# A change to a kernel

A Trainium2 kernel in raw Bass. Each change is traced through the code before it is run; then its result is given, and at the end why.

## The inputs

From the reference program:

~~~python
kernel_name = 'mk_perceiver_d1_seqx_r4_ab7ae9'
~~~

The reference program's inputs, by name, type and shape:

~~~text
x: float32 [1, 128, 256]
ctx_1024: float32 [1, 12544, 256]
L0_xattn_W: float32 [256, 256]
L0_xattn_b: float32 [256]
L0_attn_proj_w: float32 [256, 768]
L0_attn_proj_b: float32 [768]
L0_attn_filter_time: float32 [2, 1, 512, 256]
L0_ffn_norm_g: float32 [256]
L0_ffn_norm_b: float32 [256]
L0_ffn_slot_g: float32 [256]
L0_ffn_slot_b: float32 [256]
L0_ffn_scale: float32 [1]
L0_ffn_slot_embeds: float32 [16, 64, 256]
L0_ffn_Wg: float32 [16, 256, 512]
L0_ffn_bg: float32 [16, 512]
L0_ffn_Wu: float32 [16, 256, 512]
L0_ffn_bu: float32 [16, 512]
L0_ffn_Wd: float32 [16, 512, 256]
L0_ffn_bd: float32 [16, 256]
~~~

## The kernel

This version passes the check below. Parts that the changes do not touch are left out, as marked.

~~~python
import concourse.bass as bass
from concourse import mybir
from contextlib import ExitStack
def perceiver_kernel(nc, x, ctx_in, xattn_W, proj_w, proj_b, filter_time, norm_g, norm_b,
                     scale, slot_embeds, Wg, Wu, Wd, biases, columns, tables, out):
    fp32 = mybir.dt.float32
    fp32r = mybir.dt.float32r
    ALU = mybir.AluOpType
    ACT = mybir.ActivationFunctionType
    AX = mybir.AxisListType
    P = 128
    D = x.shape[2]
    DK = D // P
    KEYS = ctx_in.shape[1]
    TILES = KEYS // P
    GT = 4
    GROUPS = -(-TILES // GT)
    LAST = GROUPS - 1
    LAST_T = TILES - LAST * GT
    RING = 4
    LOOPS = (GROUPS - 5) // RING
    FIRST = 3
    ORDER = filter_time.shape[0]
    E, SL = slot_embeds.shape[0], slot_embeds.shape[1]
    F = Wg.shape[2]
    FC = F // P
    PAIRS = E * SL // P
    SLOTS = E * SL
    WSLOTS = 6
    EARLY = 2
    BSLOTS = 3
    PIECES = ((0, 1), (1, 4), (4, 8))
    FEED = 2 * EARLY
    EPS = 1e-5
    BIG = 3.0e38
    def tiles_of(g):
        return LAST_T if g == LAST else GT
    st = ExitStack()
    with st:
        def sem(name):
            return st.enter_context(nc.semaphore(name))
        def sb(name, shape, dt=fp32, where=st):
            return where.enter_context(nc.sbuf_tensor(name, shape, dt))
        bank = [st.enter_context(nc.psum_tensor(f"bank{i}", [P, 512], fp32)) for i in range(8)]
# ... lines 45 to 56 left out
        neg_half = sb("neg_half", [P, PAIRS])
        zero = sb("zero", [P, 1])
        col = sb("col", [P, 5, DK])
        scale_b = sb("scale_b", [P, 1])
# ... lines 61 to 65 left out
        O = sb("O", [P, D + 2])
# ... lines 67 to 96 left out
        WW = sb("WW", [P, DK, D + 1], fp32, pre)
# ... lines 98 to 145 left out
        dve_n = sem("dve_n")
        const_set = sem("const_set")
        var_rdy, rstd_rdy = sem("var_rdy"), sem("rstd_rdy")
        idle_set = sem("idle_set")
        xh_rdy, xhT_ps, xhT_rdy = sem("xh_rdy"), sem("xhT_ps"), sem("xhT_rdy")
        WW_ps, WW_rdy = sem("WW_ps"), sem("WW_rdy")
# ... lines 152 to 168 left out
        z_rdy, zT_ps, xn_rdy, xnT_rdy = sem("z_rdy"), sem("zT_ps"), sem("xn_rdy"), sem("xnT_rdy")
        L_ps, L_rdy, LT_ps, LT_rdy = sem("L_ps"), sem("L_rdy"), sem("LT_ps"), sem("LT_rdy")
        cmax_rdy, dexp_rdy = sem("cmax_rdy"), sem("dexp_rdy")
        disp_ps, disp_rdy, disphi_rdy = sem("disp_ps"), sem("disp_rdy"), sem("disphi_rdy")
        xnhi_rdy, xnlo_rdy = sem("xnhi_rdy"), sem("xnlo_rdy")
        sq_set, diag_rdy, shift_ps, dsum_ps = sem("sq_set"), sem("diag_rdy"), sem("shift_ps"), sem("dsum_ps")
        slots_ps, slots_rdy = sem("slots_ps"), sem("slots_rdy")
        rmax_rdy, cexp_rdy = sem("rmax_rdy"), sem("cexp_rdy")
        combT_ps, combT_rdy = sem("combT_ps"), sem("combT_rdy")
        gate_ps, up_ps, gate_rdy, up_rdy = sem("gate_ps"), sem("up_ps"), sem("gate_rdy"), sem("up_rdy")
        gelu_rdy, hid_rdy, hidT_ps, hidT_rdy = (sem("gelu_rdy"), sem("hid_rdy"), sem("hidT_ps"),
                                                sem("hidT_rdy"))
        down_ps, eout_rdy, mix_ps, res_rdy = sem("down_ps"), sem("eout_rdy"), sem("mix_ps"), sem("res_rdy")
        ctx_v = ctx_in[0, :, :].rearrange("(p j) d -> p j d", p=P)
        def times(loop, static):
            return static if loop is None else loop * RING + static
        def twice(loop, static):
            return static if loop is None else loop * (2 * RING) + static
        def raw_count(loop, g):
            n = 16 * (g // RING + 1)
            return n if loop is None else loop * 16 + n
        def load_bias(eng, p):
            s = p % BSLOTS
            for a in range(2):
                eng.dma_start(bias[a * SL:(a + 1) * SL, s, :],
                              biases[2 * p + a:2 * p + a + 1, :].broadcast_to([SL, 2 * F + D])
                              ).then_inc(ld_bias[s], 16)
        def w_gu(slot, which, lo, hi):
            if slot < EARLY:
                return early_gu[:, which, 2 * slot + lo:2 * slot + hi, :, :]
            return late_gu[slot - EARLY][:, which, lo:hi, :, :]
        def w_d(slot, lo, hi):
            if slot < EARLY:
                return early_d[:, 2 * slot + lo:2 * slot + hi, :, :]
            return late_d[slot - EARLY][:, lo:hi, :, :]
        def load_hidden(eng, p):
            for i, w in enumerate((Wg, Wu)):
                eng.dma_start(w_gu(p % WSLOTS, i, 0, 2).rearrange("p e k f -> p (e k) f"),
                              w[2 * p:2 * p + 2, :, :].rearrange("e (k p) f -> p (e k) f", p=P)
                              ).then_inc(ld_wgu[p % WSLOTS], 16)
        def load_down(eng, p):
            eng.dma_start(w_d(p % WSLOTS, 0, 2).rearrange("p e c o -> p (e c) o"),
                          Wd[2 * p:2 * p + 2, :, :].rearrange("e (c p) o -> p (e c) o", p=P)
                          ).then_inc(ld_wd[p % WSLOTS], 16)
        XH_BANK = (4, (1, 3))
        Q_BANK = (3, 4)
        def transpose_xh(pe, n):
            if n == 0:
                pe.wait_ge(xh_rdy, 1)
                for k in range(DK):
                    last = nc.tensor.transpose(bank[XH_BANK[0]][:, k * P:(k + 1) * P], xh[:, k * P:(k + 1) * P], ident)
                last.then_inc(xhT_ps, 1)
            else:
                for k in range(DK):
                    pe.wait_ge(xh_rdy, k + 2)
                    nc.tensor.transpose(bank[XH_BANK[1][k]][:, 0:P], xh[:, k * P:(k + 1) * P], ident
                                        ).then_inc(xhT_ps, 1)
        def cols(h):
            return slice(h * P, (h + 1) * P)
        block = st.enter_context(nc.Block())
        @block.sync
        def _(sp):
            sp.dma_start(x_sb[:, :], x[0, :, :]).then_inc(ld_x, 16)
            sp.dma_start(W_sb[:, :, 0:D], xattn_W.rearrange("(k p) d -> p k d", p=P)).then_inc(ld_W, 16)
            def load_rows(g):
                sp.dma_start(raw[:, g % RING, 0:tiles_of(g), :], ctx_v[:, g * GT:g * GT + tiles_of(g), :]
                             ).then_inc(ld_raw[g % RING], 16)
            load_rows(0)
            sp.wait_ge(ld_W, 16)
            load_rows(1)
            load_rows(2)
            load_rows(3)
            sp.dma_start(se, slot_embeds.rearrange("(j a) s d -> (a s) j d", a=2)).then_inc(ld_se, 16)
            sp.dma_start(filt[:, :, :], filter_time[:, 0, 0:P, :].rearrange("o t d -> t o d")
                         ).then_inc(ld_filt, 16)
            sp.dma_start(tab[:, 1:5, :], tables[:, 1:5, :]).then_inc(ld_tab, 16)
            with sp.Fori(0, FEED) as n:
                for u in range(RING):
                    sp.wait_ge(score_ps, n * RING + (u + 1))
                    sp.wait_ge(clo_rdy, n * RING + (u + 1))
                    sp.dma_start(raw[:, u, :, :], ctx_v[:, bass.ds(n * (RING * GT) + (RING + u) * GT, GT), :]
                                 ).then_inc(ld_raw[u], 16)
                    if u < 2:
                        sp.dma_start(early_gu[:, u, bass.ds(n, 1), :, :].rearrange("p e k f -> p (e k) f"),
                                     (Wg, Wu)[u][bass.ds(n, 1), :, :].rearrange("e (k p) f -> p (e k) f", p=P)
                                     ).then_inc(ld_early, 16)
                    elif u == 2:
                        sp.dma_start(early_d[:, bass.ds(n, 1), :, :].rearrange("p e c o -> p (e c) o"),
                                     Wd[bass.ds(n, 1), :, :].rearrange("e (c p) o -> p (e c) o", p=P)
                                     ).then_inc(ld_early, 16)
            for g in range(RING * (FEED + 1), GROUPS):
                sp.wait_ge(score_ps, g - RING + 1)
                sp.wait_ge(clo_rdy, g - RING + 1)
                load_rows(g)
                if g == RING * (FEED + 1):
                    sp.dma_start(pw[:, :, :], proj_w.rearrange("(k p) e -> p k e", p=P)).then_inc(ld_pw, 16)
                    sp.dma_start(pb[:, :], proj_b.rearrange("(a n) -> a n", a=1).broadcast_to([P, 3 * D])
                                 ).then_inc(ld_pw, 16)
                if g == RING * (FEED + 1) + 1:
                    for i, v in enumerate((norm_g, norm_b)):
                        sp.dma_start(g_row[:, i, :], v.rearrange("(a n) -> a n", a=1).broadcast_to([P, D])
                                     ).then_inc(ld_row, 16)
            for p in range(BSLOTS):
                load_bias(sp, p)
            sp.wait_ge(clo_rdy, GROUPS)
            sp.wait_ge(score_ps, GROUPS)
            load_hidden(sp, EARLY)
            load_hidden(sp, EARLY + 1)
            sp.wait_ge(pv_ps, GROUPS)
            load_down(sp, EARLY)
            load_down(sp, EARLY + 1)
            for p in range(EARLY + 2, WSLOTS):
                if p == WSLOTS - 1:
                    sp.wait_ge(z_rdy, 1)
                load_hidden(sp, p)
                if p == WSLOTS - 1:
                    sp.wait_ge(L_ps, len(PIECES))
                load_down(sp, p)
            def reload_hidden(p):
                sp.wait_ge(up_ps, p - WSLOTS + 1)
                load_hidden(sp, p)
            def reload_down(p):
                sp.wait_ge(down_ps, p - WSLOTS + 1)
                load_down(sp, p)
            for p in range(WSLOTS, PAIRS):
                reload_hidden(p)
                reload_down(p)
            for h in range(2):
                sp.wait_ge(res_rdy, h + 1)
                sp.dma_start(out[0, :, cols(h)], x1[:, cols(h)]).then_inc(st_out, 16)
            sp.wait_ge(st_out, 32)
        LT_BANK = (6, 7, 1)
        L_BANK = (1, 4, 0)
        DISP_BANK = (None, 3, 0)
        SLOTS_AT = (((1, 0), (5, 0)), ((4, 0), (5, 0)), ((7, 0), (0, 0)))
        UP_BANK = (2, 0)
        SE_BANK = (6, 4, 2, 6)
        V_BANK, FREQ_BANK, CONV_BANK = (2, 0), (4, 1), (5, 3)
        MIX_BANK = (1, 5)
        LAST_T_BANK, LAST_DOWN_BANK = (3, 0), (4, 6)
        @block.tensor
        def _(pe):
            def keep_busy(n):
                for _ in range(n):
                    nc.tensor.transpose(bank[0][:, 0:P], ident, ident)
            pe.wait_ge(idle_set, 1)
            for _ in range(3):
                nc.tensor.matmul(bank[7][:, 0:D], O[:, 0:P], O[:, 0:D], start=True, stop=True)
            def square_W(d):
                for e in range(DK):
                    last = nc.tensor.matmul(bank[6 + d][:, 0:D + 1], W_sb[:, e, d * P:(d + 1) * P], W_sb[:, e, :],
                                            start=(e == 0), stop=(e == DK - 1))
                last.then_inc(WW_ps, 1)
            pe.wait_ge(ld_W, 16)
            pe.wait_ge(bcol_set, 1)
            square_W(0)
            pe.wait_ge(ld_ident, 16)
            transpose_xh(pe, 0)
            square_W(1)
            def spectrum(o):
                pe.wait_ge(ld_filt, 16)
                pe.wait_ge(ld_tab, 16)
                nc.tensor.matmul(bank[4 + o][:, 0:D], dft_s, filt[:, o, :], start=True, stop=True)
                nc.tensor.matmul(bank[4 + o][:, D:2 * D], dft_c, filt[:, o, :], start=True, stop=True
                                 ).then_inc(spec_ps, 1)
            def transpose_ctx(loop, g, slot, chunks=range(DK)):
                pe.wait_ge(ld_raw[slot], raw_count(loop, g))
                for h in chunks:
                    if loop is not None or g >= 1:
                        pe.wait_ge(cTlo_rdy, twice(loop, 2 * (g - 1) + h + 1))
                    for t in range(tiles_of(g) if loop is None else GT):
                        last = nc.tensor.transpose(bank[h][:, t * P:(t + 1) * P],
                                                   raw[:, slot, t, h * P:(h + 1) * P], ident)
                    last.then_inc(cT_ps, 1)
            def scores(loop, g, n):
                pe.wait_ge(cTlo_rdy, twice(loop, 2 * g + 2))
                if g == 0:
                    pe.wait_ge(q_rdy, DK)
                if g >= 2:
                    pe.wait_ge(negm_rdy, times(loop, g - 1))
                r = g % 2
                for h in range(DK):
                    nc.tensor.matmul(bank[2 + r][:, 0:n], q_hi[:, h, :], cT_hi[:, r, h, 0:n],
                                     start=(h == 0), stop=False)
                    nc.tensor.matmul(bank[2 + r][:, 0:n], q_hi[:, h, :], cT_lo[:, r, h, 0:n],
                                     start=False, stop=False)
                    last = nc.tensor.matmul(bank[2 + r][:, 0:n], q_lo[:, h, :], cT_hi[:, r, h, 0:n],
                                            start=False, stop=(h == DK - 1))
                last.then_inc(score_ps, 1)
            def transpose_prob(loop, g, nt):
                pe.wait_ge(prob_rdy, times(loop, g + 1))
                if g >= 2:
                    pe.wait_ge(pTlo_rdy, times(loop, g - 1))
                for t in range(nt):
                    last = nc.tensor.transpose(bank[4 + g % 2][:, t * P:(t + 1) * P],
                                               prob[:, g % 2, t * P:(t + 1) * P], ident)
                last.then_inc(pT_ps, 1)
            def weigh(loop, g, slot, nt):
                pe.wait_ge(pTlo_rdy, times(loop, g + 1))
                pe.wait_ge(clo_rdy, times(loop, g + 1))
                if g == 0:
                    pe.wait_ge(one_set, 1)
                if loop is not None or g >= 2:
                    pe.wait_ge(O_upd, times(loop, g - 1))
                r = g % 2
                for t in range(nt):
                    ph, pl = pT_hi[:, r, t * P:(t + 1) * P], pT_lo[:, r, t * P:(t + 1) * P]
                    nc.tensor.matmul(bank[6 + r][:, 0:D + 2], ph, c_hi[:, slot, t, :],
                                     start=(t == 0), stop=False)
                    nc.tensor.matmul(bank[6 + r][:, 0:D], ph, c_lo[:, slot, t, :],
                                     start=False, stop=False)
                    last = nc.tensor.matmul(bank[6 + r][:, 0:D + 2], pl, c_hi[:, slot, t, :],
                                            start=False, stop=(t == nt - 1))
                last.then_inc(pv_ps, 1)
            def step(loop, i):
                if i + 1 < GROUPS:
                    transpose_ctx(loop, i + 1, (i + 1) % RING)
                if i < GROUPS:
                    scores(loop, i, GT * P if loop is not None else tiles_of(i) * P)
                if 1 <= i <= GROUPS:
                    transpose_prob(loop, i - 1, GT if loop is not None else tiles_of(i - 1))
                if i >= 2:
                    weigh(loop, i - 2, (i - 2) % RING, GT if loop is not None else tiles_of(i - 2))
            transpose_ctx(None, 0, 0)
            pe.wait_ge(WW_rdy, DK)
            pe.wait_ge(xhT_rdy, 1)
            for d in range(DK):
                for k in range(DK):
                    last = nc.tensor.matmul(bank[Q_BANK[d]][:, 0:P], WW[:, k, d * P:(d + 1) * P],
                                            xhT[:, k, :], start=(k == 0), stop=(k == DK - 1))
                last.then_inc(q_ps, 1)
            transpose_ctx(None, 1, 1)
            pe.wait_ge(minus_set, 1)
            pe.wait_ge(bb_rdy, DK)
            for k in range(DK):
                nc.tensor.matmul(bank[5][:, 0:1], xhT[:, k, :], WW[:, k, D:D + 1], start=(k == 0), stop=False)
            for k in range(DK):
                last = nc.tensor.matmul(bank[5][:, 0:1], minus[:, :], bb[:, k:k + 1],
                                        start=False, stop=(k == DK - 1))
            last.then_inc(s0_ps, 1)
            scores(None, 0, GT * P)
            transpose_ctx(None, 2, 2)
            scores(None, 1, GT * P)
            transpose_ctx(None, 3, 3)
            transpose_prob(None, 0, GT)
            scores(None, 2, GT * P)
            transpose_prob(None, 1, GT)
            weigh(None, 0, 0, GT)
            with pe.Fori(0, LOOPS) as n:
                for u in range(RING):
                    step(n, FIRST + u)
            for i in range(FIRST + RING * LOOPS, GROUPS + 2):
                step(None, i)
            pe.wait_ge(pTlo_rdy, GROUPS)
            for o in range(ORDER):
                spectrum(o)
            keep_busy(1)
            transpose_xh(pe, 1)
            pe.wait_ge(ld_pw, 32)
            for k in range(DK):
                pe.wait_ge(xhT_rdy, k + 2)
                for h in range(2):
                    last = nc.tensor.matmul(bank[V_BANK[h]][:, 0:P], xhT[:, k, :], pw[:, k, cols(h)],
                                            start=(k == 0), stop=(k == DK - 1))
                    if k == DK - 1:
                        last.then_inc(proj_ps, 1)
            def project(lo, hi, b):
                for k in range(DK):
                    last = nc.tensor.matmul(bank[b][:, 0:hi - lo], xhT[:, k, :], pw[:, k, lo:hi],
                                            start=(k == 0), stop=(k == DK - 1))
                last.then_inc(proj_ps, 1)
            def transpose_slots(n):
                k, half = n // 2, n % 2
                pe.wait_ge(se_rdy, 4 * (half + 1))
                if n == 3:
                    pe.wait_ge(seT_rdy, 1)
                for j in range(4):
                    last = nc.tensor.transpose(bank[SE_BANK[n]][:, j * P:(j + 1) * P],
                                               se[:, 4 * half + j, k * P:(k + 1) * P], ident)
                last.then_inc(seT_ps, 1)
            project(D, 2 * D, 6)
            pe.wait_ge(spec_rdy, 2 * ORDER)
            for o in range(ORDER):
                for h in range(2):
                    pe.wait_ge(v_rdy, 2 * o + h + 1)
                    for i, dft in enumerate((dft_c, dft_s)):
                        last = nc.tensor.matmul(bank[FREQ_BANK[h]][:, cols(i)], dft, vbuf[:, o, cols(h)],
                                                start=True, stop=True)
                    last.then_inc(freq_ps, 1)
                if o == 0:
                    project(2 * D, 3 * D, 7)
                for h in range(2):
                    for i, inv in enumerate((inv_s, inv_c)):
# ... lines 462 to 476 left out
            def logits(n, chunks=range(DK)):
                lo, hi = PIECES[n]
                for k in chunks:
                    last = nc.tensor.matmul(bank[L_BANK[n]][:, 0:(hi - lo) * P], xnT[:, k, :],
                                            seT[:, k, lo * P:hi * P], start=(k == 0), stop=(k == DK - 1))
                if k == DK - 1:
                    last.then_inc(L_ps, 1)
            def transposed_logits():
                for k in range(DK):
                    last = nc.tensor.matmul(bank[LT_BANK[0]][:, 0:P], seT[:, k, 0:P], xnT[:, k, :],
                                            start=(k == 0), stop=(k == DK - 1))
                last.then_inc(LT_ps, 1)
            def first_logits():
                for k in range(DK):
                    nc.tensor.matmul(bank[3][:, 0:P], xnT[:, k, :], seT[:, k, 0:P], start=(k == 0), stop=False)
            def shift_logits():
                pe.wait_ge(sq_set, 1)
                pe.wait_ge(diag_rdy, 1)
                nc.tensor.matmul(bank[3][:, 0:P], ones_sq[:, :], diag[:, :], start=False, stop=True
                                 ).then_inc(shift_ps, 1)
            def dispatch_sums():
                nc.tensor.matmul(bank[2][:, 0:1], disp[:, 0:P], ones_sq[:, 0:1], start=True, stop=True
                                 ).then_inc(dsum_ps, 1)
            def first_logits_back():
                pe.wait_ge(LT_rdy, 1)
                nc.tensor.transpose(bank[L_BANK[0]][:, 0:P], dT[:, 0, :], ident).then_inc(L_ps, 1)
            def transpose_logits(n):
                lo, hi = PIECES[n]
                pe.wait_ge(L_rdy, n if n == 1 else len(PIECES))
                for c in range(lo, hi):
                    last = nc.tensor.transpose(bank[LT_BANK[n]][:, (c - lo) * P:(c - lo + 1) * P],
                                               comb[:, c * P:(c + 1) * P], ident)
                last.then_inc(LT_ps, 1)
            def transpose_dispatch(n):
                lo, hi = PIECES[n]
                pe.wait_ge(dexp_rdy, n)
                for c in range(lo, hi):
                    last = nc.tensor.transpose(bank[DISP_BANK[n]][:, (c - lo) * P:(c - lo + 1) * P],
                                               dT[:, c, :], ident)
                last.then_inc(disp_ps, 1)
            def gather(n):
# ... lines 518 to 520 left out
                for k in range(DK):
                    b, at = SLOTS_AT[n][k]
                    to, chunk, w = bank[b][:, at:at + (hi - lo) * P], slice(k * P, (k + 1) * P), (hi - lo) * P
                    if n == 0:
                        last = nc.tensor.matmul(to, xn[:, chunk], disp[:, 0:P], start=True, stop=True)
                    else:
                        pe.wait_ge(xnlo_rdy, 1)
                        nc.tensor.matmul(to, xn_hi[:, chunk], disp_hi[:, 0:w], start=True, stop=False)
                        nc.tensor.matmul(to, xn_hi[:, chunk], disp_lo[:, 0:w], start=False, stop=False)
                        last = nc.tensor.matmul(to, xn_lo[:, chunk], disp_hi[:, 0:w], start=False, stop=True)
                    last.then_inc(slots_ps, 1)
            def combine_transpose(half):
                pe.wait_ge(cexp_rdy, half + 1)
                if half == 1:
                    pe.wait_ge(combT_rdy, 1)
                for j in range(4):
                    c = 4 * half + j
                    last = nc.tensor.transpose(bank[5][:, j * P:(j + 1) * P], comb[:, c * P:(c + 1) * P], ident)
                last.then_inc(combT_ps, 1)
# ... lines 540 to 547 left out
            def hidden_of(p, which, b, done):
                s = p % WSLOTS
                if p < EARLY:
                    pe.wait_ge(ld_early, 16 * 3 * FEED)
                else:
                    pe.wait_ge(ld_wgu[s], 32)
                for k in range(DK):
                    for a in range(2):
                        last = nc.tensor.matmul(bank[b][a * SL:(a + 1) * SL, :],
                                                slotsT[:, k, p * P + a * SL:p * P + (a + 1) * SL],
                                                w_gu(s, which, a, a + 1)[:, 0, k, :], start=(k == 0), stop=(k == DK - 1))
                last.then_inc(done, 1)
# ... lines 560 to 589 left out
            def last_transpose():
                p = PAIRS - 1
                pe.wait_ge(hid_rdy, p + 1)
                pe.wait_ge(hidT_rdy, p)
                for half in range(2):
                    for c in (2 * half, 2 * half + 1):
                        last = nc.tensor.transpose(bank[LAST_T_BANK[half]][:, (c % 2) * P:(c % 2 + 1) * P],
                                                   hid[:, c * P:(c + 1) * P], ident)
                    last.then_inc(hidT_ps, 1)
            def hidden_transpose(p):
                pe.wait_ge(hid_rdy, p + 1)
                if p >= 1:
                    pe.wait_ge(hidT_rdy, p)
                for c in range(FC):
                    last = nc.tensor.transpose(bank[3][:, c * P:(c + 1) * P], hid[:, c * P:(c + 1) * P], ident)
                last.then_inc(hidT_ps, 1)
            def mix_of(p):
                pe.wait_ge(eout_rdy, p + 1)
                if p == 0:
                    pe.wait_ge(combT_rdy, 2)
                for h in range(2):
                    if p == PAIRS - 1:
                        pe.wait_ge(eout_rdy, p + 1 + h)
                    last = nc.tensor.matmul(bank[MIX_BANK[h]][:, 0:P], combT[:, p, :], eout[:, p % 2, cols(h)],
                                            start=(p == 0), stop=(p == PAIRS - 1))
                    if h == 1 or p == PAIRS - 1:
                        last.then_inc(mix_ps, 1)
# ... lines 617 to 657 left out
        def _(act):
            act.dma_start(col[:, :, :], columns).then_inc(ld_col, 16)
            act.dma_start(ident, tables[:, 0, :]).then_inc(ld_ident, 16)
            act.dma_start(scale_b[:, :], scale.rearrange("(a n) -> a n", a=1).broadcast_to([P, 1])
                          ).then_inc(ld_scale, 16)
            act.wait_ge(idle_set, 1)
            nc.scalar.activation(alpha[:, 0:1], O[:, 0:1], ACT.Exp)
            act.wait_ge(ld_col, 16)
# ... lines 666 to 670 left out
            def rows_hi(loop, g, slot, nt):
                act.wait_ge(ld_raw[slot], raw_count(loop, g))
                if loop is not None or g >= RING:
                    act.wait_ge(pv_ps, times(loop, g - RING + 1))
                nc.scalar.activation(c_hi[:, slot, nt // 2:nt, 0:D], raw[:, slot, nt // 2:nt, :], ACT.Copy
                                     ).then_inc(chi2_rdy, 1)
# ... lines 677 to 683 left out
                nc.scalar.activation(q_hi[:, k, :], bank[Q_BANK[k]][:, 0:P], ACT.Identity,
                                     bias=WW[:, k, D:D + 1]).then_inc(qhi_rdy, 1)
            def spectrum(o):
                act.wait_ge(spec_ps, o + 1)
                nc.scalar.activation(spec[:, o, 0:2, :].rearrange("p a d -> p (a d)"), bank[4 + o][:, :], ACT.Copy
                                     ).then_inc(spec_rdy, 1)
                nc.scalar.activation(spec[:, o, 2, :], bank[4 + o][:, 0:D], ACT.Copy, scale=-1.0
                                     ).then_inc(spec_rdy, 1)
            def ctx_hi(loop, g, n, chunks=range(DK)):
                for h in chunks:
                    act.wait_ge(cT_ps, twice(loop, 2 * g + h + 1))
                    if g >= 2:
                        act.wait_ge(score_ps, times(loop, g - 1))
                    nc.scalar.activation(cT_hi[:, g % 2, h, 0:n], bank[h][:, 0:n], ACT.Copy
                                         ).then_inc(cThi_rdy, 1)
            def prob_hi(loop, g, n):
                act.wait_ge(pT_ps, times(loop, g + 1))
                if g >= 2:
                    act.wait_ge(pv_ps, times(loop, g - 1))
                nc.scalar.activation(pT_hi[:, g % 2, 0:n], bank[4 + g % 2][:, 0:n], ACT.Copy
                                     ).then_inc(pThi_rdy, 1)
            def exps(loop, g, n):
                act.wait_ge(negm_rdy, times(loop, g + 1))
                if g >= 2:
                    act.wait_ge(pT_ps, times(loop, g - 1))
                nc.scalar.activation(prob[:, g % 2, 0:n], nsc[:, g % 2, 0:n], ACT.Exp, scale=-1.0,
                                     bias=negm[:, g % RING:g % RING + 1]).then_inc(prob_rdy, 1)
                nc.scalar.activation(alpha[:, g % RING:g % RING + 1],
                                     negm[:, (g - 1) % RING:(g - 1) % RING + 1], ACT.Exp, scale=-1.0,
                                     bias=negm[:, g % RING:g % RING + 1]).then_inc(alpha_rdy, 1)
            def step(loop, i):
                full = loop is not None
                if i + 1 < GROUPS:
                    ctx_hi(loop, i + 1, (GT if full else tiles_of(i + 1)) * P)
                    rows_hi(loop, i + 1, (i + 1) % RING, GT if full else tiles_of(i + 1))
                if 1 <= i <= GROUPS:
                    prob_hi(loop, i - 1, (GT if full else tiles_of(i - 1)) * P)
                if i < GROUPS:
                    exps(loop, i, (GT if full else tiles_of(i)) * P)
            ctx_hi(None, 1, GT * P)
            rows_hi(None, 1, 1, GT)
            ctx_hi(None, 2, GT * P)
            exps(None, 0, GT * P)
            rows_hi(None, 2, 2, GT)
            prob_hi(None, 0, GT * P)
            exps(None, 1, GT * P)
            for i in range(2, FIRST):
                step(None, i)
            with act.Fori(0, LOOPS) as n:
                for u in range(RING):
                    step(n, FIRST + u)
            for i in range(FIRST + RING * LOOPS, GROUPS + 1):
                step(None, i)
            spectrum(0)
            for k in range(DK):
                act.wait_ge(xhT_ps, k + 2)
                nc.scalar.activation(xhT[:, k, :], bank[XH_BANK[1][k]][:, 0:P], ACT.Copy).then_inc(xhT_rdy, 1)
            spectrum(1)
            act.wait_ge(shift_rdy, 1)
            for j in range(PAIRS):
                nc.scalar.activation(se[:, j, :], se[:, j, :], ACT.Identity, scale=se_rstd[:, j:j + 1],
                                     bias=se_shift[:, j:j + 1]).then_inc(se_rdy, 1)
            act.wait_ge(gs_rdy, 1)
            for n in range(4):
                act.wait_ge(seT_ps, n + 1)
                k, half = n // 2, n % 2
                nc.scalar.activation(seT[:, k, half * 512:(half + 1) * 512], bank[SE_BANK[n]][:, :],
                                     ACT.Identity, scale=col[:, 1, k:k + 1], bias=col[:, 2, k:k + 1]
                                     ).then_inc(seT_rdy, 1)
            act.wait_ge(zT_ps, 1)
            k = 1
            nc.scalar.activation(xnT[:, k, :], bank[1][:, k * P:(k + 1) * P], ACT.Identity,
                                 scale=col[:, 3, k:k + 1], bias=col[:, 4, k:k + 1]).then_inc(xnT_rdy, 1)
            act.wait_ge(xn_rdy, 1)
            nc.scalar.activation(xn_hi[:, :], xn[:, :], ACT.Copy).then_inc(xnhi_rdy, 1)
            def dispatch_hi(n):
                lo, hi = PIECES[n]
                act.wait_ge(disp_ps, n)
                nc.scalar.activation(disp_hi[:, 0:(hi - lo) * P], bank[DISP_BANK[n]][:, 0:(hi - lo) * P], ACT.Copy
                                     ).then_inc(disphi_rdy, 1)
            def copy_logits(done, n):
                lo, hi = PIECES[n]
                act.wait_ge(L_ps, done + 1)
                nc.scalar.activation(comb[:, lo * P:hi * P], bank[L_BANK[n]][:, 0:(hi - lo) * P], ACT.Copy
                                     ).then_inc(L_rdy, 1)
            def exp_dispatch(n):
                lo, hi = PIECES[n]
                act.wait_ge(cmax_rdy, n)
                for c in range(lo, hi):
                    last = nc.scalar.activation(dT[:, c, :], bank[LT_BANK[n]][:, (c - lo) * P:(c - lo + 1) * P],
                                                ACT.Exp, bias=cmax[:, c:c + 1], accum_out=csum[:, c:c + 1])
                last.then_inc(dexp_rdy, 1)
            def copy_slots(n):
                lo, hi = PIECES[n]
                b, at = SLOTS_AT[n][1]
                act.wait_ge(slots_ps, 2 * n + 2)
                nc.scalar.activation(slotsT[:, 1, lo * P:hi * P], bank[b][:, at:at + (hi - lo) * P], ACT.Copy
                                     ).then_inc(slots_rdy, 1)
            act.wait_ge(diag_rdy, 1)
            nc.scalar.activation(dT[:, 0, :], bank[LT_BANK[0]][:, 0:P], ACT.Copy).then_inc(LT_rdy, 1)
            act.wait_ge(shift_ps, 1)
            nc.scalar.activation(disp[:, 0:P], bank[3][:, 0:P], ACT.Exp).then_inc(disp_rdy, 1)
            copy_logits(0, 1)
            copy_slots(0)
            exp_dispatch(1)
            def combine_copy(half):
                act.wait_ge(combT_ps, half + 1)
                act.wait_ge(disp_ps, 2)
                nc.scalar.activation(combT[:, 4 * half:4 * half + 4, :].rearrange("p j n -> p (j n)"),
                                     bank[5][:, :], ACT.Copy).then_inc(combT_rdy, 1)
            for p in range(PAIRS):
                act.wait_ge(gate_rdy, p + 1)
                nc.scalar.activation(gate[:, p % 2, :], gate[:, p % 2, :], ACT.Gelu).then_inc(gelu_rdy, 1)
                if p == 0:
                    copy_logits(1, 2)
                    dispatch_hi(1)
                    copy_logits(2, 0)
                    copy_slots(1)
                if p == 1:
                    exp_dispatch(2)
                    act.wait_ge(rmax_rdy, 1)
                    act.wait_ge(LT_ps, 3)
                    for half in range(2):
                        nc.scalar.activation(comb[:, half * 512:(half + 1) * 512],
                                             comb[:, half * 512:(half + 1) * 512], ACT.Exp, bias=rmax[:, 0:1],
                                             accum_out=rs[:, half:half + 1]).then_inc(cexp_rdy, 1)
                if p == 2:
                    dispatch_hi(2)
                    combine_copy(0)
                    copy_slots(2)
                    combine_copy(1)
                act.wait_ge(hidT_ps, p + 1)
                if p >= 1:
                    act.wait_ge(down_ps, p)
                if p == PAIRS - 1:
                    nc.scalar.activation(hidT[:, 0:2, :].rearrange("p c s -> p (c s)"),
                                         bank[LAST_T_BANK[0]][:, 0:2 * P], ACT.Copy).then_inc(hidT_rdy, 1)
                else:
                    nc.scalar.activation(hidT[:, :, :].rearrange("p c s -> p (c s)"), bank[3][:, :], ACT.Copy
                                         ).then_inc(hidT_rdy, 1)
                if p >= 1 and p - 1 + BSLOTS < PAIRS:
                    act.wait_ge(eout_rdy, p)
                    load_bias(act, p - 1 + BSLOTS)
        @block.gpsimd
        def _(pool):
            nc.gpsimd.memset(neg_half[:, :], -0.5).then_inc(const_set, 1)
            nc.gpsimd.memset(zero[:, :], 0.0).then_inc(const_set, 1)
            nc.gpsimd.memset(ones_sq[:, :], 1.0).then_inc(sq_set, 1)
            pool.wait_ge(const_set, 2)
            def power(n, dst, src, width):
                pool.wait_ge(var_rdy, n + 1)
                nc.gpsimd.tensor_tensor(dst, src, neg_half[:, 0:width], ALU.pow).then_inc(rstd_rdy, 1)
            power(0, rstd[:, 0:1], mv[:, 1:2], 1)
            def split_ctx(loop, g, slot, nt):
                pool.wait_ge(ld_raw[slot], raw_count(loop, g))
                if loop is not None or g >= RING:
                    pool.wait_ge(pv_ps, times(loop, g - RING + 1))
                nc.gpsimd.tensor_tensor(c_hi[:, slot, 0:nt // 2, 0:D], raw[:, slot, 0:nt // 2, :],
                                        zero[:, 0:1].unsqueeze(2).broadcast_to([P, nt // 2, D]), ALU.add
                                        ).then_inc(chi_rdy, 1)
                pool.wait_ge(chi_rdy, times(loop, g + 1))
                pool.wait_ge(chi2_rdy, times(loop, g + 1))
                nc.gpsimd.tensor_tensor(c_lo[:, slot, 0:nt, :], raw[:, slot, 0:nt, :],
                                        c_hi[:, slot, 0:nt, 0:D].bitcast(fp32), ALU.subtract
                                        ).then_inc(clo_rdy, 1)
            for g in range(RING):
                split_ctx(None, g, g, GT)
            with pool.Fori(0, LOOPS) as n:
                for u in range(RING):
                    split_ctx(n, RING + u, u, GT)
            split_ctx(None, LAST, LAST % RING, LAST_T)
            power(1, rstd[:, 0:1], mv[:, 1:2], 1)
            power(2, se_rstd[:, :], se_mv[:, :, 1], PAIRS)
            power(3, rstd[:, 0:1], mv[:, 1:2], 1)
        @block.vector
        def _(dve):
            count = [0]
            def link(ins):
                count[0] += 1
                ins.then_inc(dve_n, 1)
                dve.wait_ge(dve_n, count[0])
            def mean_and_variance(src):
                link(nc.vector.bn_stats(stat6[:, :], src))
                link(nc.vector.bn_aggr(mv[:, :], stat6[:, :]))
            def norm(n, src, dst, done):
                mean_and_variance(src)
                nc.vector.tensor_scalar(mv[:, 1:2], mv[:, 1:2], EPS, None, ALU.add).then_inc(var_rdy, 1)
                if n == 0:
                    dve.wait_ge(ld_col, 16)
                    nc.vector.tensor_copy(W_sb[:, :, D], col[:, 0, :]).then_inc(bcol_set, 1)
                dve.wait_ge(rstd_rdy, n + 1)
                nc.vector.tensor_scalar(dst, src, mv[:, 0:1], rstd[:, 0:1], ALU.subtract, ALU.mult
                                        ).then_inc(done, 1)
            nc.vector.memset(O[:, :], 0.0).then_inc(idle_set, 1)
            nc.vector.memset(minus[:, :], -1.0).then_inc(minus_set, 1)
            nc.vector.memset(negm[:, RING - 1:RING], BIG)
            nc.vector.memset(c_hi[:, :, :, D:D + 2].bitcast(fp32), 1.0).then_inc(one_set, 1)
            dve.wait_ge(ld_x, 16)
            norm(0, x_sb[:, :], xh[:, :], xh_rdy)
            dve.wait_ge(xhT_ps, 1)
            nc.vector.tensor_copy(xhT[:, :, :].rearrange("p k t -> p (k t)"), bank[XH_BANK[0]][:, 0:D]).then_inc(xhT_rdy, 1)
            dve.wait_ge(WW_ps, 2)
            nc.vector.tensor_scalar(WW[:, 1, :], bank[7][:, 0:D + 1], -1.0, None, ALU.mult).then_inc(WW_rdy, 1)
            def slot_stats(loop, j):
                if loop is None:
                    nc.vector.bn_stats(se_stat[:, j, :], se[:, j, :]).then_inc(stat_rdy, 1)
                else:
                    nc.vector.bn_stats(se_stat[:, bass.ds(loop + j, 1), :].rearrange("p j s -> p (j s)"),
                                       se[:, bass.ds(loop + j, 1), :].rearrange("p j d -> p (j d)")
                                       ).then_inc(stat_rdy, 1)
            def slot_variance():
                dve.wait_ge(stat_rdy, PAIRS)
                for j in range(PAIRS):
                    last = nc.vector.bn_aggr(se_mv[:, j, :], se_stat[:, j, :])
                link(last)
                nc.vector.tensor_scalar(se_mv[:, :, 1], se_mv[:, :, 1], EPS, None, ALU.add).then_inc(var_rdy, 1)
            def slot_shift():
                dve.wait_ge(rstd_rdy, 3)
                nc.vector.scalar_tensor_tensor(out=se_shift, in0=se_mv[:, :, 0], scalar=-1.0, in1=se_rstd[:, :],
                                               op0=ALU.mult, op1=ALU.mult).then_inc(shift_rdy, 1)
            def ctx_lo(loop, g, n):
                for h in range(DK):
                    dve.wait_ge(cThi_rdy, twice(loop, 2 * g + h + 1))
                    nc.vector.tensor_tensor(cT_lo[:, g % 2, h, 0:n], bank[h][:, 0:n],
                                            cT_hi[:, g % 2, h, 0:n].bitcast(fp32), ALU.subtract
                                            ).then_inc(cTlo_rdy, 1)
            def running_max(loop, g, n):
                r = g % RING
                dve.wait_ge(score_ps, times(loop, g + 1))
                if g >= 1:
                    dve.wait_ge(negm_rdy, times(loop, g))
                if g >= 2:
                    dve.wait_ge(prob_rdy, times(loop, g - 1))
                nc.vector.tensor_scalar(nsc[:, g % 2, 0:n], bank[2 + g % 2][:, 0:n], s0[:, 0:1],
                                        negm[:, (g - 1) % RING:(g - 1) % RING + 1], ALU.add, ALU.min,
                                        accum_out=negm[:, r:r + 1]).then_inc(negm_rdy, 1)
            def prob_lo(loop, g, n):
                dve.wait_ge(pThi_rdy, times(loop, g + 1))
                nc.vector.tensor_tensor(pT_lo[:, g % 2, 0:n], bank[4 + g % 2][:, 0:n],
                                        pT_hi[:, g % 2, 0:n].bitcast(fp32), ALU.subtract).then_inc(pTlo_rdy, 1)
            def update_output(loop, g, ones=2):
                r = g % RING
                dve.wait_ge(alpha_rdy, times(loop, g + 1))
                dve.wait_ge(pv_ps, times(loop, g + 1))
                if g >= 1:
                    dve.wait_ge(O_upd, times(loop, g))
                nc.vector.scalar_tensor_tensor(out=O[:, 0:D + ones], in0=O[:, 0:D + ones],
                                               scalar=alpha[:, r:r + 1],
                                               in1=bank[6 + g % 2][:, 0:D + ones], op0=ALU.mult, op1=ALU.add
                                               ).then_inc(O_upd, 1)
            def step(loop, i):
                full = loop is not None
                if i + 1 < GROUPS:
                    ctx_lo(loop, i + 1, (GT if full else tiles_of(i + 1)) * P)
                if i < GROUPS:
                    running_max(loop, i, (GT if full else tiles_of(i)) * P)
                if 1 <= i <= GROUPS:
                    prob_lo(loop, i - 1, (GT if full else tiles_of(i - 1)) * P)
                if i >= 2:
                    if i - 2 < LAST - 1:
                        update_output(loop, i - 2)
            ctx_lo(None, 0, GT * P)
            dve.wait_ge(WW_rdy, DK)
            for k in range(DK):
                dve.wait_ge(qhi_rdy, k + 1)
                nc.vector.scalar_tensor_tensor(out=q_lo[:, k, :], in0=bank[Q_BANK[k]][:, 0:P],
                                               scalar=WW[:, k, D:D + 1], in1=q_hi[:, k, :].bitcast(fp32),
                                               op0=ALU.add, op1=ALU.subtract).then_inc(q_rdy, 1)
            dve.wait_ge(s0_ps, 1)
            nc.vector.tensor_copy(s0[:, :], bank[5][:, 0:1]).then_inc(s0_rdy, 1)
            ctx_lo(None, 1, GT * P)
            dve.wait_ge(s0_rdy, 1)
            running_max(None, 0, GT * P)
            for i in range(1, FIRST):
                step(None, i)
            dve.wait_ge(ld_scale, 16)
            for i in (1, 2):
                last = nc.vector.tensor_scalar(col[:, i, :], col[:, i, :], scale_b[:, 0:1], None, ALU.mult)
            last.then_inc(gs_rdy, 1)
            dve.wait_ge(ld_se, 16)
            with dve.Fori(0, LOOPS) as n:
                for u in range(RING):
                    step(n, FIRST + u)
                    if u == 0:
                        slot_stats(n, 0)
            for i in range(FIRST + RING * LOOPS, GROUPS + 2):
                step(None, i)
                if i < FIRST + RING * LOOPS + PAIRS - LOOPS:
                    slot_stats(None, i - FIRST - RING * LOOPS + LOOPS)
            update_output(None, LAST - 1)
            update_output(None, LAST)
            dve.wait_ge(O_upd, GROUPS)
# ... lines 976 to 986 left out
            def projected(dst, b, lo, n):
                return nc.vector.scalar_tensor_tensor(out=dst, in0=bank[b][:, 0:n], scalar=rstd[:, 0:1],
                                                      in1=pb[:, lo:lo + n], op0=ALU.mult, op1=ALU.add)
# ... lines 990 to 1034 left out
            def dispatch_max(n):
                lo, hi = PIECES[n]
                dve.wait_ge(LT_ps, n + 1)
                return nc.vector.tensor_reduce(cmax[:, lo:hi],
                                               bank[LT_BANK[n]][:, 0:(hi - lo) * P].rearrange("p (j n) -> p j n", n=P),
                                               AX.X, ALU.max, negate=True)
            def inverse_sums(n):
                lo, hi = PIECES[n]
                dve.wait_ge(dexp_rdy, n)
                link(nc.vector.reciprocal(cinv[:, lo:hi], csum[:, lo:hi]))
            def dispatch_lo(n):
                lo, hi = PIECES[n]
                w = (hi - lo) * P
                dve.wait_ge(disphi_rdy, n)
                nc.vector.tensor_tensor(disp_lo[:, 0:w], bank[DISP_BANK[n]][:, 0:w],
                                        disp_hi[:, 0:w].bitcast(fp32), ALU.subtract).then_inc(disp_rdy, 1)
            def copy_slots(n):
                lo, hi = PIECES[n]
                b, at = SLOTS_AT[n][0]
                dve.wait_ge(slots_ps, 2 * n + 1)
                nc.vector.tensor_copy(slotsT[:, 0, lo * P:hi * P], bank[b][:, at:at + (hi - lo) * P]
                                      ).then_inc(slots_rdy, 1)
# ... lines 1057 to 1065 left out
            for p in range(PAIRS + 1):
                if p < PAIRS:
# ... lines 1068 to 1078 left out
                    if p == 1:
                        dve.wait_ge(L_rdy, 3)
                        nc.vector.tensor_reduce(rmax[:, :], comb[:, :], AX.X, ALU.max, negate=True
                                                ).then_inc(rmax_rdy, 1)
                    dve.wait_ge(up_ps, p + 1)
# ... lines 1084 to 1125 left out
def spectrum_tables(np, n):
    t = np.arange(n)[:, None]
    w = 2.0 * np.pi * (np.arange(n)[None, :] + 0.5) / (2 * n)
    c, s = np.cos(t * w), np.sin(t * w)
    return np.stack([np.eye(n), c, s, c.T / n, s.T / n], axis=1).astype(np.float32)
_INS = ['x', 'ctx_1024', 'L0_xattn_W', 'L0_attn_proj_w', 'L0_attn_proj_b', 'L0_attn_filter_time',
        'L0_ffn_norm_g', 'L0_ffn_norm_b', 'L0_ffn_scale', 'L0_ffn_slot_embeds', 'L0_ffn_Wg', 'L0_ffn_Wu', 'L0_ffn_Wd']
def kernel(**inputs):
# ... lines 1134 to 1139 left out
    def add(name, a):
        arrays[name] = a
        args.append(nc.dram_tensor(name, a.shape, _mybir.dt.from_np(a.dtype), kind="ExternalInput").ap())
# ... lines 1143 to 1149 left out
    args.append(nc.dram_tensor("out_0_dram", (1, 128, 256), _mybir.dt.from_np(_np.dtype("float32")),
# ... lines 1151 to 1154 left out
~~~

## The check

Each version is built for the chip and then run in the instruction-level simulator with its race detector on. The run must end, and the outputs must be finite and agree with the reference within bounds. A version can fail by a data race, a semaphore race, a deadlock, NaN or inf, wrong values, a read of memory that it has not written, or a refusal by the build. The simulator fills memory that was never written with NaN and refuses most reads of bytes that still belong to an earlier tile.

## Change 1, to the kernel above

~~~diff
--- before.py
+++ after.py
@@ -311,9 +311,10 @@
             def keep_busy(n):
                 for _ in range(n):
                     nc.tensor.transpose(bank[0][:, 0:P], ident, ident)
-            pe.wait_ge(idle_set, 1)
-            for _ in range(3):
-                nc.tensor.matmul(bank[7][:, 0:D], O[:, 0:P], O[:, 0:D], start=True, stop=True)
+            pe.wait_ge(const_set, 1)
+            for _ in range(4):
+                nc.tensor.matmul(bank[7][:, 0:D], zero[:, 0:1].broadcast_to([P, P]), zero[:, 0:1].broadcast_to([P, D]),
+                                 start=True, stop=True)
             def square_W(d):
                 for e in range(DK):
                     last = nc.tensor.matmul(bank[6 + d][:, 0:D + 1], W_sb[:, e, d * P:(d + 1) * P], W_sb[:, e, :],
~~~

### Trace

1. The single hunk is in the tensor block's opening.
   - `pe.wait_ge(idle_set, 1)` becomes `pe.wait_ge(const_set, 1)`.
   - Three matmuls reading `O[:, 0:P]` and `O[:, 0:D]` become four. Each reads `zero[:, 0:1]` broadcast to [P, P] as stationary and [P, D] as moving operand.
   - The target stays `bank[7][:, 0:D]`, with `start=True, stop=True`.
   - Touched: `zero`, `O`, bank 7, `const_set`, `idle_set`.

2. Who writes `zero`? The buffer is declared `sb("zero", [P, 1])`, fp32, one word per partition. Its only printed writer is `nc.gpsimd.memset(zero[:, :], 0.0).then_inc(const_set, 1)`. That is the second instruction of the gpsimd block, after `nc.gpsimd.memset(neg_half[:, :], -0.5).then_inc(const_set, 1)`. The third, for `ones_sq`, increments `sq_set`. So `const_set` runs 0, then 1, then 2. The name and the writer exist; what remains is whether the wait covers the writer.

3. What does the value 1 prove? With increments in program order, the first completion belongs to `neg_half`, a tile that the new matmuls never read. The count reaches 2 only once the memset of `zero` has completed too. The gpsimd block itself shows the intended count: `pool.wait_ge(const_set, 2)` stands before `power` and `split_ctx`, and `split_ctx` uses `zero`. The tensor engine waits for only 1.

4. Could something else order the two engines? By hand: gpsimd retires the memset of `neg_half`, `const_set` = 1, and the tensor queue is released. Its first instruction is a matmul whose stationary operand is `zero`. Nothing precedes that wait on the tensor queue, so no earlier wait can have covered the write. On the gpsimd side the memset of `zero` has no wait in front of it, but its completion is a separate event. The Trainium skill's GPSIMD page says completion gates whatever waits on that instruction's semaphore, and that each Q7 core moves to the next instruction when its own share is done. So while `const_set` holds 1, `zero` may be partly written or unwritten. The read by PE and the write by gpsimd have no ordering edge. This follows the change to a fault: a read-after-write race on `zero`, for all four matmuls, since none has a further wait.

5. Would the count of 1 be ambiguous as well? Both increments come from one engine's queue. Even if the memset of `zero` met the 1 first, the printed wait could not rely on it. The increments of these two memsets on one queue are an ordinary counted pair, so the uncovered tile is the stronger reading than a semaphore race.

6. Are the operands legal? Stationary and moving operands are SBUF fp32 with partitions from dim 0 (128) and a free step of 0. Sizes are 128 columns and D = 256 columns, as `out` of width 256 indicates; 256 fp32 take 1024 bytes, inside a 2 KiB bank. The Trainium skill's matmul limits of 128 stationary columns and 512 moving columns hold. It states no ban on a zero step for an operand read. The build therefore has no evident ground to refuse.

7. Does the junk result reach an output? `square_W(1)` writes `bank[7][:, 0:D + 1]` with `start=(e == 0)`, so it overwrites columns 0 to 256 whatever the warm-up left, even NaN. Both are tensor-engine writes, and the skill's PSUM page says matmuls land in issue order. DVE reads bank 7 only after `dve.wait_ge(WW_ps, 2)`. Output values are not harmed by this path.

8. What did the removed wait protect? `idle_set` covered the memset of `O`, and the tensor engine's reads of `O` here are gone. The scalar block keeps its own `act.wait_ge(idle_set, 1)` for `O[:, 0:1]`. A dropped reader also removes the hazard against `update_output`. Later tensor waits, such as `ld_W` and `bcol_set`, stand on their own, and every semaphore waited for is still reached, so no deadlock arises.

9. Weighing: the missing edge between the memset of `zero` and the first warm-up matmul exists on every schedule and is the first thing the tensor engine does. A race detector would be expected to report it. Should the matmul actually run ahead, the same gap could instead appear as a read of unwritten NaN bytes, a less likely first report. The forecast is a data race on `zero`.

Verdict before the run: it fails with a data race (chance of passing: 4 in 100).

### Result

The version failed with a data race.

~~~text
RaceCondition: Single-core race (core 0)
READ(zero) without proper synchronization with prior op WRITE(zero) which is Pool instruction #6, but this READ is only synchronized with Pool instructions through #5.
Prior Instruction I-1366 :  PL Memset out=[dt.float32@zero_set:[[1, 128], [1, 1]]] mode=Const constant=0  update:S[const_set]++1
Current Instruction I-198 :  PE Matmult wait:S[const_set]>=1 out=[dt.float32@bank7_set:[[512, 128], [1, 256]]] in=[dt.float32@zero_set:[[1, 128], [0, 256]], dt.float32@zero_set:[[1, 128], [0, 128]]] start_tensor_calc=True stop_tensor_calc=True tile_size=(128, 128) tile_position=(0, 0) 
~~~

## Trying a fix

Steps 3 and 4 found this fault. The Matmult I-198 waits for const_set>=1, which is synchronized only through Pool instruction #5, the memset of neg_half; the write of zero is Pool instruction #6, Memset I-1366, whose increment makes the count 2. The wait has to ask for 2.

~~~diff
--- before.py
+++ after.py
@@ -312,5 +312,5 @@
                 for _ in range(n):
                     nc.tensor.transpose(bank[0][:, 0:P], ident, ident)
-            pe.wait_ge(const_set, 1)
+            pe.wait_ge(const_set, 2)
             for _ in range(4):
                 nc.tensor.matmul(bank[7][:, 0:D], zero[:, 0:1].broadcast_to([P, P]), zero[:, 0:1].broadcast_to([P, D]),
~~~

A count of 2 needs both memsets, so the write of zero comes before all four matmuls. The count is reached without any help from the tensor engine, and no further printed increment of const_set exists, so neither a deadlock nor an uncounted increment is in sight. What remains is the zero-step operand, which the build already accepted, and a left-out line that relied on idle_set through the tensor engine. Both risks look small. Chance of passing: 93 in 100.

The patched version passed the check.

The run confirms that a count of 2 closes the race on `zero`, with no deadlock and no second fault; the patched version was not run on a chip. The patch cures the fault and keeps all four matmuls. The first matmul still waits for the memset of `neg_half`, which it never reads, as it did at a count of 1; the patch adds the wait for the memset of `zero`.

## Why change 1 failed

Of the producers that increment its semaphore, a counted wait covers only those needed to reach its value, as the code's counts and the message show. Before the change `idle_set` had one printed producer, the memset of `O`, so a count of 1 was exact.

On a chip (not run) the unordered read is real, but the outputs should be unharmed. `square_W(1)` starts a fresh group over `bank[7][:, 0:D + 1]`, covering the warm-up columns, before DVE reads the bank.

The trace in hindsight. The forecast was right. Step 3 decided it by asking which memset the value 1 belongs to, and step 4 held in finding no earlier wait on the tensor queue that covers the write. The result settles the operand doubt in step 6: the message prints both zero-step reads, 256 and 128 wide, in a program that was built. Step 5's doubt about an ambiguous count is settled for the first report, which names a data race. The unwritten-read possibility in step 9 shares the same gap, and the patched version closes it. Step 8 could judge the removed wait and the absence of a deadlock only from the printed lines; the pass of the patched version bears it out for the left-out ones.

To carry over. When a wait is moved to a semaphore that several instructions increment, count which producers the awaited value needs and check that the one that writes the buffer now read is among them, even for warm-up work whose result is overwritten.
